# A change to a kernel

A Trainium2 kernel in raw Bass. Each change is traced through the code before it is run; then its result is given, and at the end why.

## The reference

~~~python
import numpy as np
import jax
import jax.numpy as jnp
def _softmax(x, axis=-1):
    return jax.nn.softmax(x, axis=axis)
def _gelu(x):
    return jax.nn.gelu(x, approximate=True)
def _silu(x):
    return jax.nn.silu(x)
def _sigmoid(x):
    return jax.nn.sigmoid(x)
def _layernorm(x, axis=-1, eps=1e-05):
    m = jnp.mean(x, axis=axis, keepdims=True)
    v = jnp.var(x, axis=axis, keepdims=True)
    return (x - m) / jnp.sqrt(v + eps)
def _scatter_add(tgt, idx, src, axis=0):
    return tgt.at[idx].add(src)
def _segment_sum(src, seg, n):
    return jax.ops.segment_sum(src, seg, n)
kernel_name = 'mk_rec_standalone_d1_rec_r8_120f6f'
def setup_inputs(seed: int=0):
    np.random.seed(seed)
    _w = jnp.asarray
    def _rec_inputs():
        import jax
        import jax.numpy as jnp
        _rk = jax.random.key(seed)
        r_x = -0.000611745 + 1.00059 * jax.random.normal(jax.random.fold_in(_rk, 1), (2048, 39, 16), jnp.float32)
        return r_x
    r_x = _rec_inputs()
    def _L0_rec_setup():
        import jax, jax.numpy as jnp
        import numpy as np
        key = jax.random.key(seed)
        k1, k2, k3 = jax.random.split(key, 3)
        B, M, D = (512, 39, 16)
        H = [128, 128]
        x = jax.random.normal(k1, (B, M, D), dtype=jnp.float32)
        W0 = jax.random.normal(k2, (1, M * M, H[0]), dtype=jnp.float32) * 0.05
        W1 = jax.random.normal(k3, (1, M * H[0], H[1]), dtype=jnp.float32) * 0.05
        return {'x': x, 'W0': W0, 'W1': W1}
    _L0_rec_all = _L0_rec_setup()
    _L0_rec_in = {k: v for k, v in _L0_rec_all.items() if k in ('W0', 'W1')}
    del _L0_rec_all
    return {'r_x': r_x, 'L0_rec_W0': _L0_rec_in['W0'], 'L0_rec_W1': _L0_rec_in['W1']}
def reference(r_x, L0_rec_W0, L0_rec_W1):
    import jax
    import jax.numpy as jnp
    def _L0_rec_ref(x, W0, W1):
        import jax, jax.numpy as jnp
        import numpy as np
        m = x.shape[1]
        x0 = x
        xk = x
        outs = []
        for W in (W0, W1):
            Hk = xk.shape[1]
            Hn = W.shape[-1]
            Wr = W.reshape(m, Hk, Hn)
            xk = jnp.einsum('bid,bjd,ijh->bhd', x0, xk, Wr)
            outs.append(xk)
        result = jnp.concatenate(outs, axis=1)
        return jnp.sum(result, axis=-1)
    y = _L0_rec_ref(r_x, L0_rec_W0, L0_rec_W1)
    return y
_drawn_inputs = setup_inputs
def setup_inputs(seed=0):
    import zlib
    import numpy as np
    out = dict(_drawn_inputs(seed))
    spreads = {}
    factors = {}
    for name, (base, spread) in spreads.items():
        noise = np.random.default_rng([zlib.crc32(name.encode()), seed]).standard_normal(out[name].shape)
        drawn = base * np.exp(spread * noise) if base else spread * noise
        out[name] = jnp.asarray(drawn.astype(out[name].dtype))
    for name, factor in factors.items():
        out[name] = (out[name] * factor).astype(out[name].dtype)
    return out
~~~

## The kernel

This version passes the check below. Lines that stand in the diff are not repeated here, as marked.

~~~python
from contextlib import ExitStack
import numpy as np
import concourse.bass as bass
from concourse import mybir
F32 = mybir.dt.float32
F32R = mybir.dt.float32r
ALU = mybir.AluOpType
COPY = mybir.ActivationFunctionType.Copy
SQUARE = mybir.ActivationFunctionType.Square
P = 128
B, M, D = 2048, 39, 16
H = 128
GC = 512
NG = B * D // GC
TILES = 7
FULL = TILES - 1
LEFT = range(18, 30)
PICKED = range(14, 34)
SUB = 32
LO_ROW = 2 * SUB
NQ = GC // P
BQ = P // D
MI = M + 1
# ... lines 24 to 48 stand in the diff
FINAL_AT = 2
EARLY = 2
def pieces_of(gi):
    extra = PIECES - CB
# ... lines 53 to 90 stand in the diff
        def sem(name):
            return ctx.enter_context(nc.semaphore(name))
        w0h = sb("w0h", [P, len(SPLIT), H], F32R)
# ... lines 94 to 110 stand in the diff
        x1 = sb("x1", [P, GC])
        x1th = sb("x1th", [P, NQ, H], F32R)
        x1tl = sb("x1tl", [P, NQ, H], F32R)
        xdr = sb("xdr", [P, NQ, MI])
        xdhl = sb("xdhl", [P, 2, NQ, 2, MI], F32R)
# ... lines 116 to 131 stand in the diff
        xbd_zero = sem("xbd_zero")
        w1_in = sem("w1_in")
# ... lines 134 to 142 stand in the diff
        xd_in = sem("xd_in")
# ... lines 144 to 150 stand in the diff
        low_dve = sem("low_dve")
        low_pool = sem("low_pool")
        main_done = sem("main_done")
        x1_ready = sem("x1_ready")
        turned = sem("turned")
        x1t_high = sem("x1t_high")
        x1t_low = sem("x1t_low")
        g_done = sem("g_done")
        g_high = sem("g_high")
        g_low = sem("g_low")
        fin_done = sem("fin_done")
        out1_ready = sem("out1_ready")
        out2_ready = sem("out2_ready")
        outs_dma = sem("outs_dma")
        def tile_n(g, t):
            return TILES * g + t + 1
        def nth_of(tiles, g, t):
            return len(tiles) * g + tiles.index(t) + 1
        def nth(j, gi, bufs):
            return CB // bufs * j + gi // bufs + 1
        def wait_product(eng, g, t):
            if t in POOL_PROD:
                eng.wait_ge(prod_pool, nth_of(POOL_PROD, g, t))
            else:
                eng.wait_ge(prod_dve, nth_of(DVE_PROD, g, t))
        def wait_high(eng, g, t):
            eng.wait_ge(high_done, nth_of(SPLIT, g, t))
        def wait_low(eng, g, t):
            if t in POOL_LOW:
                eng.wait_ge(low_pool, nth_of(POOL_LOW, g, t))
# ... lines 181 to 195 stand in the diff
            b0 = (gi % CB) * (NB // CB) + q * BQ
            return slice(b0, b0 + BQ)
        def g_psum(q):
            return pg[:, q % 2, 0:BQ * MI].rearrange("p (b i) -> p i b", b=BQ)
        block = ctx.enter_context(nc.Block())
        @block.sync
        def _(sp):
            def load_x(j, gi):
                sp.dma_start(xs[:, gi % XSB, :], xa[CB * j + gi]).then_inc(xs_in[gi % XSB], 16)
# ... lines 205 to 211 stand in the diff
                n = min(NW, M - NW * p)
                if p:
                    sp.wait_ge(w1_ready, p)
                sp.dma_start(outs[:, :, :].rearrange("p a b -> p (a b)")[:, 0:n * H],
                             w1[:, NW * p * H:(NW * p + n) * H])\
                  .then_inc(w1_in if p < PIECES - 1 else outs_dma, 16)
            def blocks(gi, first, some):
                if first:
                    sp.wait_ge(xbd_zero, 1)
                s = gi % 2
                for b in some:
                    rows = slice(D * b, D * b + D)
                    sp.dma_start(xbd[rows, s, :, :, b, :].rearrange("p q s i -> p (q s) i").bitcast(F32),
                                 xdhl[rows, s, :, :, :].rearrange("p q s i -> p (q s) i").bitcast(F32))\
                      .then_inc(xbd_in[s], 16)
            def send(c):
                sp.wait_ge(out1_ready, c + 1)
                sp.wait_ge(out2_ready, c + 1)
                sp.dma_start(out[c], outs[:, :, :]).then_inc(outs_dma, 16)
            def chunk(j, first, last):
                for gi in range(CB):
                    g = CB * j + gi
                    sp.wait_ge(xd_low, g + 1)
                    if not (last and gi + 1 >= CB):
                        load_xd(g + 1)
                    if not (first and gi == 0):
                        sp.wait_ge(main_done, tile_n(g, 0))
                    blocks(gi, first and gi < 2, range(EARLY))
                    if not (last and gi + 2 >= CB):
                        wait_product(sp, g, 3)
                        wait_product(sp, g, 5)
# ... lines 243 to 251 stand in the diff
                        for p in pieces_of(gi):
# ... lines 253 to 259 stand in the diff
            load_right(0, 0)
# ... lines 261 to 267 stand in the diff
            chunk(0, True, False)
            with sp.Fori(1, NCH - 1) as j:
                chunk(j, False, False)
            chunk(NCH - 1, False, True)
            send(NCH - 1)
# ... lines 273 to 294 stand in the diff
                if t == 0 and not fresh:
                    pe.wait_ge(x1_ready, g - 1)
                o = acc[:, gi % 2, :]
                if t in WHOLE:
                    wait_product(pe, g, t)
                    nc.tensor.matmul(o, w0w[:, WHOLE.index(t), :], fw[:, WHOLE.index(t), :], start=False, stop=False)\
                      .then_inc(main_done, 1)
                    return
                if t == FULL:
                    if gi % 2 == 0:
                        pe.wait_ge(sq_ready, CP * j + gi // 2 + 1)
                    nc.tensor.matmul(o, w0q[:, gi % 2, :], sq[:, :], start=False, stop=True).then_inc(main_done, 1)
                    return
                wait_high(pe, g, t)
                wait_low(pe, g, t)
                s = SPLIT.index(t)
                wh, wl = w0h[:, s, :], w0l[:, s, :]
                nc.tensor.matmul(o, wh, fh[:, s, :], start=t == 0, stop=False)
                nc.tensor.matmul(o, wl, fh[:, s, :], start=False, stop=False)
                nc.tensor.matmul(o, wh, fl[:, BUF[s], :], start=False, stop=False).then_inc(main_done, 1)
            def g_tile(j, g, gi, q, fresh, after_final):
                s = gi % 2
                if q == 0:
                    pe.wait_ge(x1t_low, g + 1)
                    pe.wait_ge(xbd_in[s], 16 * BQ * nth(j, gi, 2))
                    if after_final is not None:
                        pe.wait_ge(out2_ready, after_final)
                if not (fresh and q < 2):
                    pe.wait_ge(g_low, NQ * g + q - 1)
                o = pg[:, q % 2, 0:BQ * MI]
                xh = xbd[:, s, q, 0, :, :].rearrange("p b i -> p (b i)")
                xl = xbd[:, s, q, 1, :, :].rearrange("p b i -> p (b i)")
                nc.tensor.matmul(o, x1th[:, q, :], xh, start=True, stop=False)
                nc.tensor.matmul(o, x1th[:, q, :], xl, start=False, stop=False)
                nc.tensor.matmul(o, x1tl[:, q, :], xh, start=False, stop=True).then_inc(g_done, 1)
            def final(c):
                pe.wait_ge(g_low, CB * NQ * (c + 1))
                pe.wait_ge(w1_ready, PIECES)
                o = pg[:, 0, 0:NB]
                for i in range(M):
                    nc.tensor.matmul(o, w1h[:, i, :], gh[:, i, :], start=i == 0, stop=False)
                    nc.tensor.matmul(o, w1l[:, i, :], gh[:, i, :], start=False, stop=False)
                    last = nc.tensor.matmul(o, w1h[:, i, :], gl[:, i, :], start=False, stop=i == M - 1)
                last.then_inc(fin_done, 1)
            def chunk(j, first, last):
# ... lines 340 to 352 stand in the diff
                            for q in G_AT.get(k, ()):
                                g_tile(j, g - 1, gi - 1, q, first and gi == 1,
# ... lines 355 to 364 stand in the diff
            with pe.Fori(1, NCH - 1) as j:
                chunk(j, False, False)
            chunk(NCH - 1, False, True)
            fill_turn(NG - 1, CB - 1, False)
            for q in range(NQ):
                g_tile(NCH - 1, NG - 1, CB - 1, q, False, None)
            final(NCH - 1)
        @block.scalar
        def _(act):
            def high(g, gi, t, first):
                s = SPLIT.index(t)
                if not (first and gi == 0):
# ... lines 377 to 400 stand in the diff
                if not first:
                    act.wait_ge(xbd_in[gi % 2], 16 * BQ * (nth(j, gi, 2) - 1))
                nc.scalar.activation(xdhl[:, gi % 2, :, 0, :], xdr[:, :, :], COPY).then_inc(xd_high, 1)
# ... lines 404 to 410 stand in the diff
                if q == 0 and freed is not None:
                    act.wait_ge(fin_done, freed)
                    act.wait_ge(out1_ready, freed)
                nc.scalar.activation(gh[:, :, g_at(gi, q)], g_psum(q), COPY).then_inc(g_high, 1)
            def final_out(c):
                act.wait_ge(fin_done, c + 1)
                act.wait_ge(outs_dma, 16 * (c + 1))
                nc.scalar.activation(outs[:, 1, :], pg[:, 0, 0:NB], COPY).then_inc(out2_ready, 1)
            def w1_piece(p):
                n = min(NW, M - NW * p)
                if p < PIECES - 1:
                    act.wait_ge(w1_in, 16 * (p + 1))
                else:
                    act.wait_ge(outs_dma, 16)
                nc.scalar.activation(w1h[:, NW * p:NW * p + n, :],
                                     outs[:, :, :].rearrange("p a b -> p (a b)")[:, 0:n * H], COPY)\
                  .then_inc(w1_high, 1)
            def chunk(j, first, last):
                for gi in range(CB):
                    g = CB * j + gi
                    prev = not (first and gi == 0)
                    more = not (last and gi == CB - 1)
                    pieces = pieces_of(gi) if first else ()
                    if prev:
                        x1_out(g - 1, gi - 1, first and gi == 1)
                    if prev and not (first and gi == 1):
                        g_high_part(g - 2, gi - 2, 3, None)
                    if prev:
# ... lines 439 to 446 stand in the diff
                        final_out(j - 1)
                    if prev:
                        g_high_part(g - 1, gi - 1, 0, j if gi == 1 and not first else None)
# ... lines 450 to 457 stand in the diff
                        xd_split(j, gi + 1, first and gi == 0)
                    if prev:
# ... lines 460 to 469 stand in the diff
              .then_inc(w0_high, 1)
            q_rows = slice(n * H, (n + 2) * H)
            nc.scalar.activation(x1th[:, 0:2, :], w0a_raw[:, q_rows].rearrange("p (t h) -> p t h", h=H), COPY)\
              .then_inc(w0_high, 1)
            nc.scalar.activation(w0q[:, :, :], w0b_raw[:, q_rows].rearrange("p (t h) -> p t h", h=H), COPY)\
              .then_inc(w0_high, 1)
            xd_split(0, 0, True)
            high(0, 0, 0, True)
            high(0, 0, 2, True)
            chunk(0, True, False)
            with act.Fori(1, NCH - 1) as j:
                chunk(j, False, False)
            chunk(NCH - 1, False, True)
            x1_out(NG - 1, CB - 1, False)
            g_high_part(NG - 2, CB - 2, 3, None)
            turned_high(NG - 1, CB - 1)
            for q in range(NQ):
                g_high_part(NG - 1, CB - 1, q, None)
            final_out(NCH - 1)
        @block.vector
        def _(dve):
# ... lines 491 to 506 stand in the diff
                wait_high(dve, g, t)
                wait_fl_free(dve, g, gi, t, first)
                nc.vector.tensor_tensor(fl[:, BUF[s], :], f_at(t), fh[:, s, :], ALU.subtract)\
# ... lines 510 to 521 stand in the diff
                nc.vector.tensor_tensor(gl[:, :, g_at(gi, q)], g_psum(q), gh[:, :, g_at(gi, q)],
                                        ALU.subtract).then_inc(g_low, 1)
            def chunk(j, first, last):
                for gi in range(CB):
                    g = CB * j + gi
                    prev = not (first and gi == 0)
                    more = not (last and gi == CB - 1)
                    product(j, gi, 4, first)
                    if prev and not (first and gi == 1):
                        g_low_part(g - 2, gi - 2, 3)
                    product(j, gi, 5, first)
                    if prev:
                        turned_low(g - 1, gi - 1)
                    low(g, gi, 4, first)
                    if more:
                        product(j, gi + 1, 0, False)
                        product(j, gi + 1, 2, False)
                    if prev:
                        g_low_part(g - 1, gi - 1, 0)
                        g_low_part(g - 1, gi - 1, 1)
                    if gi % 2 == 0:
                        squares_low(CP * j + gi // 2, gi // 2)
                    if more:
                        low(g + 1, gi + 1, 0, False)
# ... lines 546 to 552 stand in the diff
            nc.vector.tensor_tensor(w0w[:, :, :],
                                    w0a_raw[:, (n + 2) * H:(n + 4) * H].rearrange("p (t h) -> p t h", h=H),
                                    w0b_raw[:, (n + 2) * H:(n + 4) * H].rearrange("p (t h) -> p t h", h=H),
                                    ALU.add).then_inc(w0_ready, 1)
            dve.wait_ge(w0_high, 3)
            nc.vector.tensor_tensor(w0l[:, :, :], w0a_raw[:, 0:n * H].rearrange("p (t h) -> p t h", h=H),
                                    w0h[:, :, :], ALU.subtract).then_inc(w0_ready, 1)
            last = w0b_raw[:, n * H:(n + 2) * H].rearrange("p (t h) -> p t h", h=H)
            nc.vector.tensor_tensor(last, last, w0q[:, :, :], ALU.subtract).then_inc(w0_sum, 1)
# ... lines 562 to 568 stand in the diff
            low(0, 0, 2, True)
            chunk(0, True, False)
            with dve.Fori(1, NCH - 1) as j:
                chunk(j, False, False)
            chunk(NCH - 1, False, True)
            g_low_part(NG - 2, CB - 2, 3)
            turned_low(NG - 1, CB - 1)
            for q in range(NQ):
                g_low_part(NG - 1, CB - 1, q)
        @block.gpsimd
        def _(pool):
            def product(j, gi, t, first):
                g = CB * j + gi
                pool.wait_ge(xr_in[gi % 2], 16 * nth(j, gi, 2))
                pool.wait_ge(xs_in[gi % XSB], 16 * nth(j, gi, XSB))
                wait_fw_free(pool, g, gi, t, first)
                nc.gpsimd.tensor_tensor(fw[:, WHOLE.index(t), :], xr[:, gi % 2, LOADED.index(t), :], xs[:, gi % XSB, :],
                                        ALU.mult).then_inc(prod_pool, 1)
            def low(g, gi, t, first):
                s = SPLIT.index(t)
                wait_high(pool, g, t)
# ... lines 590 to 599 stand in the diff
                                        ALU.subtract).then_inc(xd_low, 1)
            def w1_piece(p):
                n = min(NW, M - NW * p)
                pool.wait_ge(w1_high, p + 1)
                nc.gpsimd.tensor_tensor(w1l[:, NW * p:NW * p + n, :],
                                        outs[:, :, :].rearrange("p a b -> p (a b)")[:, 0:n * H]
                                        .rearrange("p (n h) -> p n h", h=H),
                                        w1h[:, NW * p:NW * p + n, :], ALU.subtract).then_inc(w1_ready, 1)
            def first_out(c):
                pool.wait_ge(g_low, CB * NQ * (c + 1))
                pool.wait_ge(outs_dma, 16 * (c + 1))
                nc.gpsimd.tensor_tensor(outs[:, 0, :], gh[:, M, :], gl[:, M, :], ALU.add)\
                  .then_inc(out1_ready, 1)
            def chunk(j, first, last):
                for gi in range(CB):
                    g = CB * j + gi
                    more = not (last and gi == CB - 1)
                    pieces = pieces_of(gi) if first else ()
                    if gi == 1 and not first:
                        first_out(j - 1)
                    low(g, gi, 5, first)
                    for p in pieces[:1]:
# ... lines 622 to 632 stand in the diff
                    for p in pieces[1:]:
                        w1_piece(p)
# ... lines 635 to 642 stand in the diff
            xd_split(0, 0)
            chunk(0, True, False)
            with pool.Fori(1, NCH - 1) as j:
                chunk(j, False, False)
            chunk(NCH - 1, False, True)
            first_out(NCH - 1)
def kernel(r_x, L0_rec_W0, L0_rec_W1):
    import concourse.bacc as bacc
    from concourse.bass_utils import run_bass_kernel_spmd
    x = np.asarray(r_x)
    w0 = np.asarray(L0_rec_W0).reshape(M, M, H)
    w1 = np.asarray(L0_rec_W1).reshape(M, H, H)
    xt = x.transpose(1, 0, 2).reshape(M, NG, GC)
    xa = np.ascontiguousarray(xt[np.arange(P) % M].transpose(1, 0, 2))
    rows = [*PICKED, *LEFT]
    xpairs = np.ascontiguousarray(np.tile(xt[rows].reshape(SUB, NG // 2, 2, GC).transpose(1, 2, 0, 3)
                                          .reshape(NG // 2, 2 * SUB, GC), (1, 2, 1)))
    xo = np.ones((B * D, MI), x.dtype)
    xo[:, 0:M] = x.transpose(0, 2, 1).reshape(B * D, M)
    xd = np.ascontiguousarray(xo.reshape(NG, NQ, P, MI).transpose(0, 2, 1, 3))
# ... lines 663 to 678 stand in the diff
    xb = np.ascontiguousarray(xt[right[list(LOADED)]].transpose(2, 1, 0, 3))
    arrays = {
# ... lines 681 to 687 stand in the diff
    out = nc.dram_tensor("out_dram", (NCH, P, 2, NB), F32, kind="ExternalOutput").ap()
    build(nc, *args, out)
    r = run_bass_kernel_spmd(nc, [{f"{n}_dram": a for n, a in arrays.items()}], core_ids=[0])
    got = r.results[0]["out_dram"]
    return np.ascontiguousarray(got.transpose(0, 3, 2, 1)).reshape(B, 2 * H)
~~~

## The check

Each version is built for the chip and then run in the instruction-level simulator with its race detector on. The run must end, and the outputs must be finite and agree with the reference within bounds. A version can fail by a data race, a semaphore race, a deadlock, NaN or inf, wrong values, a read of memory that it has not written, or a refusal by the build. The simulator fills memory that was never written with NaN and refuses most reads of bytes that still belong to an earlier tile. The race detector takes semaphore waits and drains, with what follows from them, as order. Queue order serves between TensorE's matmuls and transposes, except in the row-tile case below; on another engine it does not order a compute instruction's write after an earlier compute instruction's read, whatever the distance. It also counts as data races, when nothing orders them, two engines on one PSUM bank and 32-partition quadrant, reads included; two matmuls from different row tiles of one tiling mode into one bank and quadrant; and two Pool instructions in which different Q7 cores both read or both write the same 16 partitions, the cores being counted from each operand's start partition. A wait on an engine's compute instruction covers its earlier compute instructions. Most reads of SBUF or PSUM bytes last written under another tensor's name are refused, padding included.

## Change 1, to the kernel above

~~~diff
--- before.py
+++ after.py
@@ -24,25 +24,23 @@
 CB = 8
 NB = CB * GC // D
 NCH = NG // CB
-REP = (0, 2, 4)
-LOADED = (1, 3, 5)
+LOADED = range(6)
 WHOLE = (1, 3)
 SPLIT = (0, 2, 4, 5)
 POOL_PROD = (1, 3)
 DVE_PROD = (0, 2, 4, 5)
 POOL_LOW = (5,)
 DVE_LOW = (0, 2, 4)
-BUF = (0, 1, 0, 2)
+BUF = (0, 1, 0, 1)
 F_ALONE = 5
-SHARES = {0: (-1, 4), 4: (0, 0)}
+F_SHARES = {0: (-1, 4), 4: (0, 0)}
+FL_SHARES = {0: (-1, 4), 4: (0, 0), 2: (-1, 5), 5: (0, 2)}
 ORDER = (*SPLIT, FULL, FULL, *WHOLE)
 MAINS = [0, 1, 2, 3, None, 4, 5, FULL]
 NW = 4
 PIECES = -(-M // NW)
 STEPS = len(MAINS)
-SLOT = {0: 0, 2: 1, "turn": 2, 4: 3}
-FILL_AT = {2: ("turn", 0), 3: (2,), 6: (4,)}
-RING = 4
+TURN_AT = 2
 G_AT = {4: (0, 1), 6: (2,), 7: (3,)}
 XSB = 2
 CP = CB // 2
@@ -53,38 +51,33 @@
     return range(gi + min(gi, extra), gi + 1 + min(gi + 1, extra))
 def pair_slots():
     pairs = [(i, j) for i in range(M) for j in range(i, M) if i != j or i not in LEFT]
-    cap = {(v, r): len(range(v, P, M)) * (len(REP) if r else len(LOADED)) for v in range(M) for r in (0, 1)}
-    held = {place: [] for place in cap}
-    def options(pair):
-        for v, w in {pair, pair[::-1]}:
-            yield v, 0
-            if w in PICKED:
-                yield v, 1
+    cap = {v: len(range(v, P, M)) * len(LOADED) for v in range(M)}
+    held = {v: [] for v in cap}
     def settle(pair, tried):
-        for place in options(pair):
-            if place in tried:
+        for v in pair:
+            if v in tried:
                 continue
-            tried.add(place)
-            if len(held[place]) < cap[place]:
-                held[place].append(pair)
+            tried.add(v)
+            if len(held[v]) < cap[v]:
+                held[v].append(pair)
                 return True
-            for other in held[place]:
+            for other in held[v]:
                 if settle(other, tried):
-                    held[place].remove(other)
-                    held[place].append(pair)
+                    held[v].remove(other)
+                    held[v].append(pair)
                     return True
         return False
     for pair in pairs:
         assert settle(pair, set())
-    free = {(v, r): [(t, m) for t in (REP if r else LOADED) for m in range(v, P, M)] for v, r in cap}
-    return [(*free[v, r].pop(), v, i + j - v) for (v, r), got in held.items() for i, j in sorted(got)]
+    free = {v: [(t, m) for t in LOADED for m in range(v, P, M)] for v in cap}
+    return [(*free[v].pop(), v, i + j - v) for v, got in held.items() for i, j in sorted(got)]
 def left_rows(u):
     n = len(PICKED)
     for k, i in enumerate(LEFT):
         yield SUB * u + PICKED.index(i), i, "high"
         yield SUB * u + n + k, i, "weight's low"
         yield LO_ROW + SUB * u + PICKED.index(i), i, "low"
-def build(nc, xa, xb, xd, xpairs, w0a, w0b, w1, sel, ident, out):
+def build(nc, xa, xb, xd, xpairs, w0a, w0b, w1, ident, out):
     with ExitStack() as ctx:
         def sb(name, shape, dt=F32):
             return ctx.enter_context(nc.sbuf_tensor(name, shape, dt))
@@ -94,17 +87,15 @@
         w0l = sb("w0l", [P, len(SPLIT), H], F32R)
         w0q = sb("w0q", [P, 2, H], F32R)
         w0w = sb("w0w", [P, len(WHOLE), H])
-        selr = sb("selr", [P, 2, len(REP), P], F32R)
         w1h = sb("w1h", [P, M, H], F32R)
         w1l = sb("w1l", [P, M, H], F32R)
         gh = sb("gh", [P, MI, NB], F32R)
         gl = sb("gl", [P, MI, NB], F32R)
         xs = sb("xs", [P, XSB, GC])
-        xp = sb("xp", [P, 2, GC])
-        xhl = sb("xhl", [P, GC], F32R)
+        xp = sb("xp", [P, GC])
         sq = sb("sq", [P, GC], F32R)
         xr = sb("xr", [P, 2, len(LOADED), GC])
-        f = sb("f", [P, 2 * GC])
+        f = sb("f", [P, GC])
         fh = sb("fh", [P, len(SPLIT), GC], F32R)
         fl = sb("fl", [P, max(BUF) + 1, GC], F32R)
         fw = sb("fw", [P, len(WHOLE), GC])
@@ -116,16 +107,16 @@
         xbd = sb("xbd", [P, 2, NQ, 2, BQ, MI], F32R)
         outs = sb("outs", [P, 2, NB])
         idn = sb("idn", [P, P])
-        ring = ctx.enter_context(nc.psum_tensor("ring", [P, RING, GC], F32))
+        xl = ctx.enter_context(nc.psum_tensor("xl", [P, GC], F32))
+        fp = ctx.enter_context(nc.psum_tensor("fp", [P, 2, GC], F32))
+        turn = ctx.enter_context(nc.psum_tensor("turn", [P, GC], F32))
         acc = ctx.enter_context(nc.psum_tensor("acc", [P, 2, GC], F32))
         pg = ctx.enter_context(nc.psum_tensor("pg", [P, 2, GC], F32))
         xr_flat = xr[:, 1, :, :].rearrange("p s c -> p (s c)")
-        sel_raw = f[:, 0:2 * len(REP) * P]
         w0a_raw = xr_flat[:, 0:len(ORDER) * H]
         w0b_raw = fw[:, :, :].rearrange("p s c -> p (s c)")[:, 0:len(ORDER) * H]
         consts_in = sem("consts_in")
         ident_in = sem("ident_in")
-        sel_ready = sem("sel_ready")
         w0_sum = sem("w0_sum")
         w0_high = sem("w0_high")
         w0_ready = sem("w0_ready")
@@ -134,9 +125,8 @@
         w1_high = sem("w1_high")
         w1_ready = sem("w1_ready")
         xs_in = [sem(f"xs_in{n}") for n in range(XSB)]
-        xp_in = [sem("xp_in0"), sem("xp_in1")]
-        x_high = sem("x_high")
-        x_low = sem("x_low")
+        xp_in = sem("xp_in")
+        xl_ready = sem("xl_ready")
         xr_in = [sem("xr_in0"), sem("xr_in1")]
         sq_high = sem("sq_high")
         sq_ready = sem("sq_ready")
@@ -144,7 +134,6 @@
         xd_high = sem("xd_high")
         xd_low = sem("xd_low")
         xbd_in = [sem("xbd_in0"), sem("xbd_in1")]
-        rep_done = sem("rep_done")
         prod_dve = sem("prod_dve")
         prod_pool = sem("prod_pool")
         high_done = sem("high_done")
@@ -181,15 +170,17 @@
             else:
                 eng.wait_ge(low_dve, nth_of(DVE_LOW, g, t))
         def f_at(t):
-            return f[:, 0:GC] if t == F_ALONE else ring[:, SLOT[t], :]
+            return f[:, :] if t == F_ALONE else fp[:, BUF[SPLIT.index(t)], :]
         def wait_fw_free(eng, g, gi, t, first):
             if not (first and gi == 0):
                 eng.wait_ge(main_done, tile_n(g - 1, t))
-        def wait_f_alone_free(eng, g, gi, first):
-            if not (first and gi == 0):
-                wait_low(eng, g - 1, F_ALONE)
+        def wait_f_free(eng, g, gi, t, first):
+            dg, dt = F_SHARES.get(t, (-1, t))
+            if not (first and gi == 0 and dg < 0):
+                wait_high(eng, g + dg, dt)
+                wait_low(eng, g + dg, dt)
         def wait_fl_free(eng, g, gi, t, first):
-            dg, dt = SHARES.get(t, (-1, t))
+            dg, dt = FL_SHARES.get(t, (-1, t))
             if not (first and gi == 0 and dg < 0):
                 eng.wait_ge(main_done, tile_n(g + dg, dt))
         def g_at(gi, q):
@@ -205,7 +196,7 @@
             def load_right(j, gi):
                 sp.dma_start(xr[:, gi % 2, :, :], xb[CB * j + gi]).then_inc(xr_in[gi % 2], 16)
             def load_pair(j, pi):
-                sp.dma_start(xp[:, pi % 2, :], xpairs[CP * j + pi]).then_inc(xp_in[pi % 2], 16)
+                sp.dma_start(xp[:, :], xpairs[CP * j + pi]).then_inc(xp_in, 16)
             def load_xd(g):
                 sp.dma_start(xdr[:, :, :], xd[g]).then_inc(xd_in, 16)
             def w1_load(p):
@@ -243,9 +234,9 @@
                         load_x(j, gi + 2)
                         load_right(j, gi + 2)
                     blocks(gi, False, range(EARLY, BQ))
-                    if gi % 2 == 0 and not (last and gi + 4 >= CB):
+                    if gi % 2 == 0 and not (last and gi + 2 >= CB):
                         sp.wait_ge(sq_ready, CP * j + gi // 2 + 1)
-                        load_pair(j, gi // 2 + 2)
+                        load_pair(j, gi // 2 + 1)
                     if gi == 2 and not first:
                         send(j - 1)
                     if first:
@@ -253,7 +244,6 @@
                             if p + 1 < PIECES:
                                 w1_load(p + 1)
             load_pair(0, 0)
-            sp.dma_start(sel_raw, sel).then_inc(consts_in, 16)
             load_x(0, 0)
             sp.dma_start(w0a_raw, w0a).then_inc(consts_in, 16)
             sp.dma_start(w0b_raw, w0b).then_inc(consts_in, 16)
@@ -261,7 +251,6 @@
             load_xd(0)
             sp.dma_start(idn[:, :], ident).then_inc(ident_in, 16)
             load_x(0, 1)
-            load_pair(0, 1)
             sp.wait_ge(w0_ready, 3)
             load_right(0, 1)
             w1_load(0)
@@ -273,22 +262,12 @@
             sp.wait_ge(outs_dma, 16 * (NCH + 1))
         @block.tensor
         def _(pe):
-            def fill_rep(j, gi, t, first):
-                g = CB * j + gi
-                if not (first and gi == 0):
-                    wait_low(pe, g - 1, t)
-                pn, u = CP * j + gi // 2, gi % 2
-                if t == 0 and u == 0:
-                    pe.wait_ge(x_low, pn + 1)
-                nc.tensor.matmul(ring[:, SLOT[t], :], selr[:, u, REP.index(t), :], xhl[:, :],
-                                 start=True, stop=True).then_inc(rep_done, 1)
             def fill_turn(g, gi, fresh):
                 pe.wait_ge(x1_ready, g + 1)
                 if not fresh:
                     pe.wait_ge(x1t_low, g)
                 for q in range(NQ):
-                    last = nc.tensor.transpose(ring[:, SLOT["turn"], q * H:(q + 1) * H],
-                                               x1[:, q * P:(q + 1) * P], idn[:, :])
+                    last = nc.tensor.transpose(turn[:, q * H:(q + 1) * H], x1[:, q * P:(q + 1) * P], idn[:, :])
                 last.then_inc(turned, 1)
             def main(j, gi, t, fresh):
                 g = CB * j + gi
@@ -340,13 +319,8 @@
                 for gi in range(CB):
                     g = CB * j + gi
                     for k in range(STEPS):
-                        if k in FILL_AT:
-                            for what in FILL_AT[k]:
-                                if what == "turn":
-                                    if not (first and gi == 0):
-                                        fill_turn(g - 1, gi - 1, first and gi == 1)
-                                elif not (last and gi == CB - 1):
-                                    fill_rep(j if gi + 1 < CB else j + 1, (gi + 1) % CB, what, False)
+                        if k == TURN_AT and not (first and gi == 0):
+                            fill_turn(g - 1, gi - 1, first and gi == 1)
                         if MAINS[k] is not None:
                             main(j, gi, MAINS[k], first and gi < 2)
                         if not (first and gi == 0):
@@ -355,10 +329,6 @@
                                        j if gi == 1 and not first else None)
                         if k == FINAL_AT and gi == 1 and not first:
                             final(j - 1)
-            pe.wait_ge(sel_ready, 1)
-            fill_rep(0, 0, 0, True)
-            fill_rep(0, 0, 2, True)
-            fill_rep(0, 0, 4, True)
             pe.wait_ge(w0_ready, 3)
             pe.wait_ge(ident_in, 16)
             chunk(0, True, False)
@@ -377,24 +347,25 @@
                     act.wait_ge(main_done, tile_n(g - 1, t))
                 wait_product(act, g, t)
                 nc.scalar.activation(fh[:, s, :], f_at(t), COPY).then_inc(high_done, 1)
-            def squares(pn, pi, fresh):
+            def squares(j, pi, fresh):
+                pn = CP * j + pi
                 if not fresh:
                     act.wait_ge(main_done, tile_n(2 * pn - 1, FULL))
-                nc.scalar.activation(sq[:, :], xp[:, pi % 2, :], SQUARE).then_inc(sq_high, 1)
+                act.wait_ge(xp_in, 16 * (pn + 1))
+                nc.scalar.activation(sq[:, :], xp[:, :], SQUARE).then_inc(sq_high, 1)
                 act.wait_ge(sq_high, 2 * pn + 1)
-                act.wait_ge(x_low, pn + 1)
-                nc.scalar.activation(xp[LO_ROW:P, pi % 2, :], xp[LO_ROW:P, pi % 2, :], SQUARE).then_inc(sq_high, 1)
+                nc.scalar.activation(xp[LO_ROW:P, :], xp[LO_ROW:P, :], SQUARE).then_inc(sq_high, 1)
             def x1_out(g, gi, fresh):
                 act.wait_ge(main_done, tile_n(g, FULL))
                 if not fresh:
                     act.wait_ge(turned, g)
                 nc.scalar.activation(x1[:, :], acc[:, gi % 2, :], COPY).then_inc(x1_ready, 1)
-            def x_split(j, pi, fresh):
-                pn = CP * j + pi
-                act.wait_ge(xp_in[pi % 2], 16 * (CP // 2 * j + pi // 2 + 1))
+            def left_out(j, gi, fresh):
+                g = CB * j + gi
+                act.wait_ge(xs_in[gi % XSB], 16 * nth(j, gi, XSB))
                 if not fresh:
-                    act.wait_ge(rep_done, len(REP) * 2 * pn)
-                nc.scalar.activation(xhl[:, :], xp[:, pi % 2, :], COPY).then_inc(x_high, 1)
+                    act.wait_ge(prod_dve, len(DVE_PROD) * g)
+                nc.scalar.activation(xl[:, :], xs[:, gi % XSB, :], COPY).then_inc(xl_ready, 1)
             def xd_split(j, gi, first):
                 g = CB * j + gi
                 act.wait_ge(xd_in, 16 * (g + 1))
@@ -404,7 +375,7 @@
             def turned_high(g, gi):
                 act.wait_ge(turned, g + 1)
                 nc.scalar.activation(x1th[:, :, :],
-                                     ring[:, SLOT["turn"], :].rearrange("p (q h) -> p q h", h=H), COPY)\
+                                     turn[:, :].rearrange("p (q h) -> p q h", h=H), COPY)\
                   .then_inc(x1t_high, 1)
             def g_high_part(g, gi, q, freed):
                 act.wait_ge(g_done, NQ * g + q + 1)
@@ -439,8 +410,10 @@
                         turned_high(g - 1, gi - 1)
                     high(g, gi, 4, first)
                     high(g, gi, 5, first)
+                    if more:
+                        left_out(j, gi + 1, False)
                     if gi % 2 == 0:
-                        squares(CP * j + gi // 2, gi // 2, first and gi == 0)
+                        squares(j, gi // 2, first and gi == 0)
                     for p in pieces[:1]:
                         w1_piece(p)
                     if gi == 1 and not first:
@@ -450,8 +423,6 @@
                         g_high_part(g - 1, gi - 1, 1, None)
                     if more:
                         high(g + 1, gi + 1, 0, False)
-                    if gi % 2 == 0 and not (last and gi + 2 >= CB):
-                        x_split(j, gi // 2 + 1, False)
                     if more:
                         high(g + 1, gi + 1, 2, False)
                     if more:
@@ -460,10 +431,7 @@
                         g_high_part(g - 1, gi - 1, 2, None)
                     for p in pieces[1:]:
                         w1_piece(p)
-            x_split(0, 0, True)
-            act.wait_ge(consts_in, 48)
-            nc.scalar.activation(selr[:, :, :, :], sel_raw.rearrange("p (u t m) -> p u t m", u=2, m=P), COPY)\
-              .then_inc(sel_ready, 1)
+            left_out(0, 0, True)
             act.wait_ge(w0_sum, 1)
             n = len(SPLIT)
             nc.scalar.activation(w0h[:, :, :], w0a_raw[:, 0:n * H].rearrange("p (t h) -> p t h", h=H), COPY)\
@@ -491,16 +459,10 @@
             def product(j, gi, t, first):
                 g = CB * j + gi
                 if t == 0:
-                    dve.wait_ge(xs_in[gi % XSB], 16 * nth(j, gi, XSB))
-                if t in REP:
-                    dve.wait_ge(rep_done, nth_of(REP, g, t))
-                    right = ring[:, SLOT[t], :]
-                else:
+                    dve.wait_ge(xl_ready, g + 1)
                     dve.wait_ge(xr_in[gi % 2], 16 * nth(j, gi, 2))
-                    right = xr[:, gi % 2, LOADED.index(t), :]
-                if t == F_ALONE:
-                    wait_f_alone_free(dve, g, gi, first)
-                nc.vector.tensor_tensor(f_at(t), right, xs[:, gi % XSB, :], ALU.mult)\
+                wait_f_free(dve, g, gi, t, first)
+                nc.vector.tensor_tensor(f_at(t), xl[:, :], xr[:, gi % 2, LOADED.index(t), :], ALU.mult)\
                   .then_inc(prod_dve, 1)
             def low(g, gi, t, first):
                 s = SPLIT.index(t)
@@ -510,12 +472,12 @@
                   .then_inc(low_dve, 1)
             def squares_low(pn, pi):
                 dve.wait_ge(sq_high, 2 * pn + 2)
-                nc.vector.tensor_tensor(sq[LO_ROW:P, :], xp[LO_ROW:P, pi % 2, :], sq[LO_ROW:P, :], ALU.subtract)\
+                nc.vector.tensor_tensor(sq[LO_ROW:P, :], xp[LO_ROW:P, :], sq[LO_ROW:P, :], ALU.subtract)\
                   .then_inc(sq_ready, 1)
             def turned_low(g, gi):
                 dve.wait_ge(x1t_high, g + 1)
                 nc.vector.tensor_tensor(x1tl[:, :, :],
-                                        ring[:, SLOT["turn"], :].rearrange("p (q h) -> p q h", h=H),
+                                        turn[:, :].rearrange("p (q h) -> p q h", h=H),
                                         x1th[:, :, :], ALU.subtract).then_inc(x1t_low, 1)
             def g_low_part(g, gi, q):
                 dve.wait_ge(g_high, NQ * g + q + 1)
@@ -546,7 +508,7 @@
                         low(g + 1, gi + 1, 2, False)
                     if prev:
                         g_low_part(g - 1, gi - 1, 2)
-            dve.wait_ge(consts_in, 48)
+            dve.wait_ge(consts_in, 32)
             n = len(SPLIT)
             nc.vector.tensor_tensor(w0a_raw[:, 0:n * H], w0a_raw[:, 0:n * H], w0b_raw[:, 0:n * H],
                                     ALU.add).then_inc(w0_sum, 1)
@@ -562,7 +524,6 @@
             dve.wait_ge(w0_sum, 2)
             nc.vector.tensor_tensor(w0q[:, :, :], last, x1th[:, 0:2, :], ALU.add).then_inc(w0_ready, 1)
             dve.wait_ge(w0_ready, 3)
-            dve.wait_ge(sel_ready, 1)
             product(0, 0, 0, True)
             product(0, 0, 2, True)
             low(0, 0, 0, True)
@@ -590,10 +551,6 @@
                 wait_fl_free(pool, g, gi, t, first)
                 nc.gpsimd.tensor_tensor(fl[:, BUF[s], :], f_at(t), fh[:, s, :], ALU.subtract)\
                   .then_inc(low_pool, 1)
-            def x_split(pn, pi):
-                pool.wait_ge(x_high, pn + 1)
-                nc.gpsimd.tensor_tensor(xhl[LO_ROW:P, :], xp[LO_ROW:P, pi % 2, :],
-                                        xhl[LO_ROW:P, :], ALU.subtract).then_inc(x_low, 1)
             def xd_split(g, gi):
                 pool.wait_ge(xd_high, g + 1)
                 nc.gpsimd.tensor_tensor(xdhl[:, gi % 2, :, 1, :], xdr[:, :, :], xdhl[:, gi % 2, :, 0, :],
@@ -622,11 +579,6 @@
                         w1_piece(p)
                     if more:
                         product(j, gi + 1, 1, False)
-                    if gi % 2 == 0 and not (last and gi + 2 >= CB):
-                        pn = CP * j + gi // 2 + 1
-                        wait_product(pool, g + 1, 1)
-                        x_split(pn, gi // 2 + 1)
-                        pool.wait_ge(x_low, pn + 1)
                     if more:
                         product(j, gi + 1, 3, False)
                         xd_split(g + 1, gi + 1)
@@ -635,8 +587,6 @@
             nc.gpsimd.memset(xbd[:, :, :, :, :, :].rearrange("p u q s b i -> p (u q s b i)").bitcast(F32), 0.0)\
               .then_inc(xbd_zero, 1)
             pool.wait_ge(xbd_zero, 1)
-            x_split(0, 0)
-            pool.wait_ge(x_low, 1)
             pool.wait_ge(w0_ready, 3)
             product(0, 0, 1, True)
             product(0, 0, 3, True)
@@ -663,16 +613,11 @@
     right = np.zeros((FULL, P), np.int64)
     w0a = np.zeros((P, len(ORDER), H), w0.dtype)
     w0b = np.zeros((P, len(ORDER), H), w0.dtype)
-    sel = np.zeros((P, 2, len(REP), P), np.float32)
     for t, m, i, j in pair_slots():
         w0a[m, ORDER.index(t)] = w0[i, j]
         if i != j:
             w0b[m, ORDER.index(t)] = w0[j, i]
         right[t, m] = j
-        if t in REP:
-            for u in range(2):
-                for row in (0, LO_ROW):
-                    sel[row + SUB * u + PICKED.index(j), u, REP.index(t), m] = 1.0
     for u in range(2):
         for m, i, what in left_rows(u):
             (w0b if what == "weight's low" else w0a)[m, ORDER.index(FULL) + u] = w0[i, i]
@@ -681,7 +626,7 @@
         "xa": xa, "xb": xb, "xd": xd, "xpairs": xpairs,
         "w0a": w0a.reshape(P, len(ORDER) * H), "w0b": w0b.reshape(P, len(ORDER) * H),
         "w1": np.ascontiguousarray(w1.transpose(1, 0, 2)).reshape(P, M * H),
-        "sel": sel.reshape(P, 2 * len(REP) * P), "ident": np.eye(P, dtype=np.float32),
+        "ident": np.eye(P, dtype=np.float32),
     }
     nc = bacc.Bacc("TRN2", target_bir_lowering=False, num_devices=1)
     args = [nc.dram_tensor(f"{n}_dram", a.shape, F32, kind="ExternalInput").ap() for n, a in arrays.items()]
~~~

### Trace

1. Hunks in order.
- Constants: `REP`, `SLOT`, `FILL_AT`, `RING` go. `LOADED = range(6)`, `BUF = (0, 1, 0, 1)`; `F_SHARES`, `FL_SHARES` and `TURN_AT` come.
- `pair_slots`: places keyed by left row only. `build` loses `sel`.
- SBUF: `selr` and `xhl` go, `xp` and `f` halve, `fl` drops to 2 buffers, `xr` doubles.
- PSUM: `ring` becomes `xl`, `fp`, `turn`.
- Semaphores: `sel_ready`, `x_high`, `x_low`, `rep_done` go; `xp_in` becomes single; `xl_ready` is new.
- Helpers: `f_at`, `wait_f_free`, `wait_fl_free`.
- SP: pair loading is one ahead. PE: `fill_rep` goes. ACT: `left_out` replaces `x_split`. DVE: `product` reads `xl` and `xr`. Pool: `x_split` and its waits go. Host: `sel` goes.

2. Does `pair_slots` still find places? There are 780 pairs less 12 LEFT diagonals, 768. Capacity is 6 x 128 = 768: 24 for each of 11 rows, 18 for each of 28. The fit is exact, so Hall's condition matters. For 38 rows without a high one: 741 - 12 = 729 against 744. Without a LEFT one: 730 against 750. For the 28 low rows: 394 against 504. For 28 + 9: 691 against 720. These tight cases hold, and `settle` is augmenting-path matching, so the assert holds. `free[v].pop()` yields rows congruent to v, agreeing with `xt[np.arange(P) % M]`.

3. Host shapes and names. `xt[right[list(LOADED)]].transpose(2, 1, 0, 3)` is (NG, 128, 6, 512), matching `xr[:, gi % 2, :, :]`. Array order xa, xb, xd, xpairs, w0a, w0b, w1, ident matches `build`. Ranges have `.index`. No printed use of a removed name remains.

4. SBUF bytes per partition: w0 tensors 6144, w1h/w1l 39936, gh/gl 81920, xs 4096, xp 2048, sq 2048, xr 24576, f 2048, fh 8192, fl 4096, fw 4096, x1/x1th/x1tl 6144, xdr 640, xdhl 2560, xbd 20480, outs 2048, idn 512. Sum 211584. The Trainium skill's SBUF page gives 224 KiB less a 16 KiB descriptor scratch, about 208 KiB = 212992. About 1.4 KiB remains; growth is 1024 bytes. PSUM: 1 + 2 + 1 + 2 + 2 = 8 banks, exactly full.

5. Operand legality. The product takes `xl[:, :]` from PSUM and `xr` from SBUF. The PSUM page of the Trainium skill allows VectorE one PSUM tensor input, so this is legal. Output is fp32, into `fp` or `f`. `left_out` writes fp32 PSUM from ScalarE. Pool's `low` touches only t = 5, whose `f_at` is SBUF `f`; Pool therefore never sees PSUM.

6. `xl`: can ACT overwrite it, or collide in its bank, while DVE reads? `left_out` for group g waits `prod_dve >= 4 * g`. DVE's order is products 4, 5 of g, then 0, 2 of g+1, so the count 4(g+1) means product 5 of g is complete. The reader waits `xl_ready, g + 1` at t = 0, and later tiles follow that wait. For g = 0 `fresh` skips; for gi + 1 = 8, `nth(j, 8, 2)` = 4j + 5 is the next chunk's first load. Ordered both ways.

7. `fp` banks: t = 0 and 4 use bank 0, t = 2 bank 1. Product 4 waits high and low of (g, 0); product 0 of g+1 waits those of (g, 4); product 2 waits (g-1, 2) by default; product 5 waits ACT's and Pool's reads of (g-1, 5). `low` waits `wait_high`, so the ACT read and DVE read of a bank never overlap. DVE's own read-then-write is covered by `low_dve`, not by queue order. The first-trip skips apply only where dg < 0; product(0, 0, 4) needs high_done 1 and low_dve 1, both supplied in the preludes.

8. `fl` with two buffers: t = 5 (Pool) waits main_done of (g, 2), t = 2 (DVE) of (g-1, 5), t = 0 of (g-1, 4), t = 4 of (g, 0). Each main waits its `low`, so writes of different engines are ordered through PE as well.

9. Does low(g+1, 2) waiting on main(g, 5) close a cycle? main 5 needs high(g, 5), Pool low(g, 5) and the steps before k = 6. Pool low needs main 2, whose low was issued an iteration earlier. At k = 4, g_tile q = 0, 1 of g-1 need g_low 4(g-1)-1 and 4(g-1); the latter is g_low_part(g-2, 3), after product 4. `turned_low(g-1)` also precedes. main 4 needs low(g, 4), issued before DVE reaches low(g+1, 2). No dependency returns there.

10. `left_out(g+1)` after high(g, 5) waits product 5 of g, which high(g, 5) already needed. DVE then waits for it in product 0 of g+1, with low(g, 4) already issued. At the chunk head gi = 1, `final` needs g_low_part(g-2, 3), after product 4 only. The prelude: ACT `left_out` first, needing xs_in; then w0 work driven by DVE; then high. DVE does w0 work before products. This progresses.

11. `xp` single: SP waits `sq_ready` for pair pn, following DVE's read, which waited sq_high 2pn + 2, hence both ACT squares. Only then does the next DMA start, so one DMA is in flight and 16(pn + 1) is unambiguous. Pair 4 in a chunk is the next chunk's pair 0; the last chunk stops after gi = 4. Loading pair 1 needs only products of g = 0 and squares of pair 0. In chunk 0 the w1 loads come after `load_pair` in an iteration, and pieces of iteration gi precede squares of gi + 1 on ACT, so no cycle appears.

12. `xs` and `xr` reuse. SP waits products 3 (Pool) and 5 (DVE). The ACT read of `xs` precedes `xl_ready`, which DVE awaited before product 5, so it is covered transitively. DVE waits `xr_in` once per group at t = 0. `w0a_raw` needs 1024 of xr slot 1's 3072 elements, and `load_right(0, 1)` follows w0_ready 3. `consts_in` now gets two DMAs, matching 32. ACT reads w0 after `w0_sum`, inheriting DVE's wait.

13. Removed waits. `x_low` guarded `xp` squares against Pool's split, now gone; `xp_in` replaces it. PE's `wait_low` guarded ring refills, now gone. Pool's extra waits surrounded operands at partition 64; remaining Pool operands start at 0. `turn` keeps its `x1_ready`/`x1t_low`/`x1t_high` chain, and four transposes write it all.

14. Weighing: no fault was found. The riskiest accesses are ACT's write of `xl` beside DVE readers, closed by `act.wait_ge(prod_dve, len(DVE_PROD) * g)`, and the narrow SBUF total. Values should be at least as exact, since left and right factors are plain fp32 copies. The forecast is a pass, with the space margin and an overlooked wait cycle as residual doubt.

Verdict before the run: it passes the check (chance of passing: 88 in 100).

### Result

The version passed the check. It also gave the right result on a Trainium2 chip.

## Why change 1 passed

A near version was refused by the build:

~~~text
AssertionError: ran out of SBUF while allocating tensor outs (dt.float32[128, 2, 256]); need 2048B, have 1760B (base=227584, top=229344)
  line 633, in kernel: build(nc, *args, out)
  line 107, in build: outs = sb("outs", [P, 2, NB])
  line 82, in sb: return ctx.enter_context(nc.sbuf_tensor(name, shape, dt))
~~~

From that version to this one:

~~~diff
--- before.py
+++ after.py
@@ -32,7 +32,8 @@
 POOL_LOW = (5,)
 DVE_LOW = (0, 2, 4)
-BUF = (0, 1, 0, 2)
+BUF = (0, 1, 0, 1)
 F_ALONE = 5
-SHARES = {0: (-1, 4), 4: (0, 0)}
+F_SHARES = {0: (-1, 4), 4: (0, 0)}
+FL_SHARES = {0: (-1, 4), 4: (0, 0), 2: (-1, 5), 5: (0, 2)}
 ORDER = (*SPLIT, FULL, FULL, *WHOLE)
 MAINS = [0, 1, 2, 3, None, 4, 5, FULL]
@@ -175,10 +176,10 @@
                 eng.wait_ge(main_done, tile_n(g - 1, t))
         def wait_f_free(eng, g, gi, t, first):
-            dg, dt = SHARES.get(t, (-1, t))
+            dg, dt = F_SHARES.get(t, (-1, t))
             if not (first and gi == 0 and dg < 0):
                 wait_high(eng, g + dg, dt)
                 wait_low(eng, g + dg, dt)
         def wait_fl_free(eng, g, gi, t, first):
-            dg, dt = SHARES.get(t, (-1, t))
+            dg, dt = FL_SHARES.get(t, (-1, t))
             if not (first and gi == 0 and dg < 0):
                 eng.wait_ge(main_done, tile_n(g + dg, dt))
~~~

The deciding place is SBUF. The near version kept `BUF = (0, 1, 0, 2)`, so `fl = sb("fl", [P, max(BUF) + 1, GC], F32R)` took three buffers, 6144 B. With that, the tensors before `outs` total 211072 B. The message puts `base=227584`, so allocation starts 16512 B up, probably the 16 KiB descriptor reserve plus 128 B. `top=229344` left 1760 B, against 2048 B for `outs` and then 512 B for `idn`: 800 B short.

`BUF = (0, 1, 0, 1)` removes one buffer, 2048 B. The same arithmetic leaves 1248 B. The deciding limit comes from the message; the SBUF skill page's 224 KiB less 16 KiB gives nearly the same.

Sharing slot 1 between tiles 2 and 5 needs new order: DVE writes `fl` for 2, Pool for 5. `FL_SHARES` adds `2: (-1, 5), 5: (0, 2)`, so `wait_fl_free` makes each writer wait for `main_done` of the other tile's last reading matmul. `F_SHARES` keeps the old pairs, because in `f_at` tile 5 uses SBUF `f` and tile 2 its own `fp` bank. The version with `BUF` changed but `SHARES` left alone is not run; it would likely race on `fl`.

The trace in hindsight. Steps 4 and 8 decided it: the byte total of 211584 with a growth of 1024 recounts exactly, and the waits on the shared `fl` slot are right. One false figure, step 4: "About 1.4 KiB remains". By the message's `base` and `top`, 1248 B remain, 160 B fewer than the 1408 B of the trace's subtraction. Step 11's "needs only" also leaves out SP's earlier waits on `xd_low` and `xbd_zero`; both are met in Pool's prelude, so its conclusion stands. The margin doubt of step 14 is settled by the build, and the wait-cycle doubt by the run that ended. Step 2 checked selected subsets, not every one; the assert held in the build. The chip's result is reported separately and agrees.

To carry over. When a change grows one SBUF tensor and pays by letting two tiles share a buffer, add up the bytes to the last allocation, then check that each writer of the shared slot waits for the other tile's last reader.
